# A change to a kernel

A Trainium2 kernel in raw Bass. Each change is traced through the code before it is run; then its result is given, and at the end why.

## The inputs

From the reference program:

~~~python
kernel_name = 'mk_xattn_ffn_d1_seqx_r8_1b0d84'
~~~

The reference program's inputs, by name, type and shape:

~~~text
x: float32 [64, 64, 256]
ctx_2048: float32 [64, 64, 256]
mask_BxSx4224_bf0: bool [64, 64, 528]
L0_xattn_wq: float32 [256, 256]
L0_xattn_wk: float32 [256, 256]
L0_xattn_wv: float32 [256, 256]
L0_xattn_wo: float32 [256, 256]
L0_ffn_router_weight: float32 [32, 256]
L0_ffn_w_gate: float32 [32, 256, 96]
L0_ffn_w_up: float32 [32, 256, 96]
L0_ffn_w_down: float32 [32, 96, 256]
L0_ffn_sw_gate: float32 [256, 512]
L0_ffn_sw_up: float32 [256, 512]
L0_ffn_sw_down: float32 [512, 256]
L0_ffn_sgate_w: float32 [256, 1]
~~~

## The kernel

This version passes the check below. Parts that the changes do not touch are left out, as marked.

~~~python
from contextlib import ExitStack
import numpy as np
import concourse.bass as bass
from concourse import mybir
ALU = mybir.AluOpType
ACT = mybir.ActivationFunctionType
AXIS = mybir.AxisListType
F32 = mybir.dt.float32
F32R = mybir.dt.float32r
BF16 = mybir.dt.bfloat16
F16 = mybir.dt.float16
I32 = mybir.dt.int32
U32 = mybir.dt.uint32
P = 128
D = 256
DC = D // P
SEQ = 64
EXPERTS = 32
# ... lines 19 to 27 left out
def build_xattn_moe(nc, x, ctx_t, wq_t, wk_t, wv, wo_t, router_t, w_gate_up, w_down,
# ... lines 29 to 31 left out
    blocks = tiles // 2
# ... lines 33 to 38 left out
    GT = 4
# ... lines 40 to 57 left out
    with ExitStack() as stack:
        def sb(name, shape, dt=F32):
            return stack.enter_context(nc.sbuf_tensor(name, shape, dt))
# ... lines 61 to 69 left out
            return which[:, n * 2 * D:(n + 1) * 2 * D].rearrange("p (j d) -> p j d", j=2)
        resid = sb("resid", [P, tiles, D])
        (hnt_rounded,) = under(("hnt_rounded", DC * tokens, F32R))
        hnt = sb("hnt", [P, DC, tokens])
        hn_hi = sb("hn_hi", [P, DC, GT * P], F32R)
        (gu_rounded,) = under(("gu_rounded", DC * EXPERTS * 2 * F, F32R))
        w_gu = sb("w_gu", [P, DC, EXPERTS, 2 * F])
        dead_gu = w_gu[:, :, :, :].rearrange("p c e f -> p (c e f)")
        scaled = [dead_gu[:, 1024 + 1024 * n:2048 + 1024 * n].rearrange("p (t d) -> p t d", t=4) for n in range(2)]
        hn_hi_last = gu_rounded[:, 0:DC * GT * P].rearrange("p (c t) -> p c t", c=DC)
        (ws_rounded,) = under(("ws_rounded", DC * 2 * FS, F32R))
        ws_gu = sb("ws_gu", [P, DC, 2 * FS])
# ... lines 82 to 87 stand in the diff
        plain, split = under(("att_plain", 12 * 512, F32), ("att_split", 4 * 512, F32R))
        hn_lo_all = hnt_rounded[:, :].rearrange("p (c t) -> p c t", c=DC)
        ws_lo = ws_rounded[:, :].rearrange("p (c e) -> p c e", c=DC)
        hn_hi_drain = plain_r[:, 3 * 512:5 * 512].rearrange("p (c t) -> p c t", c=DC)
        arena = sb("arena", [P, 8192])
        w_dn = arena[0:F, 0:EXPERTS * D].rearrange("f (e d) -> f e d", e=EXPERTS)
        picked = [arena[:, 2048 * n:2048 * n + 2048].rearrange("p (t k d) -> p t k d", t=2, k=TOP)
                  for n in range(YR)]
        xn, xn_r = by_tile(plain, 0), by_tile(plain_r, 0)
        values = [plain[:, 512 * at:512 * at + 1024].rearrange("p (q d) -> p q d", q=4) for at in (1, 7)]
        ctxt_sb = [by_chunk(plain, 3 + n) for n in range(2)]
        qt, kt = by_chunk(plain, 5), by_chunk(plain, 6)
        keys_of = [plain[:, 0:12 * 512].rearrange("p (n c t) -> p n c t", n=12, c=DC)[:, 3 + u:7:3 - u, :, :]
                   for u in range(2)]
        probs = plain[:, 9 * 512:9 * 512 + 256].rearrange("p (j s k) -> p j s k", j=2, s=2)
        probs_r = plain_r[:, 9 * 512:9 * 512 + 256].rearrange("p (j q) -> p j q", j=2)
        probst = plain[:, 10 * 512:10 * 512 + 256].rearrange("p (j q) -> p j q", j=2)
        xnt_hi, xnt_lo, ctxt_hi, ctxt_lo = (by_chunk(split, n) for n in range(4))
        wd_hi = plain_r[:, 5 * 512:7 * 512].rearrange("p (f d) -> p f d", f=FB)
        wd_lo = [plain_r[:, at:at + D] for at in (11 * 512, 11 * 512 + 256, 9 * 512 + 256, 10 * 512 + 256)]
        act_hi = split[:, 0:FB * 512].rearrange("p (f t) -> p f t", f=FB)
# ... lines 109 to 114 stand in the diff
        arena2 = sb("arena2", [P, 4096])
        w_hi = [by_chunk(w_hi_all, n) for n in range(4)]
        w_lo = [by_chunk(w_lo_all, n) for n in range(4)]
        gt = [arena2[:, 512 * n:512 * n + 512].rearrange("p (s c q) -> p s c q", s=2, c=DC)
              for n in range(2)]
        gu_copy = [hnt[:, s, 0:4 * DC * 2 * F].rearrange("p (q c f) -> p q c f", q=4, c=DC) for s in range(2)]
        dn_copy = act_t[0:F, :, :].rearrange("f b w -> f (b w)").rearrange("f (s q d) -> f s q d", s=2, q=4)
        down_e = [arena2[:, 1024 + 512 * n:1536 + 512 * n].rearrange("p (s d) -> p s d", s=2)
                  for n in range(DOWNS)]
        act_e = [arena2[:, 3072 + 192 * n:3264 + 192 * n].rearrange("p (s f) -> p s f", s=2)
                 for n in range(2)]
        act_e_r = [w_lo_all[:, 1024 + 192 * n:1216 + 192 * n].rearrange("p (s f) -> p s f", s=2)
# ... lines 127 to 151 left out
        logits = sb("logits", [P, tiles, EXPERTS + 1])
# ... lines 153 to 161 left out
        before = sb("before", [P, P], F16)
# ... lines 163 to 178 left out
        slot_no = sb("slot_no", [P, slot_tiles])
        count_ci = sb("count_ci", [EXPERTS, 1], I32)
        padded_ci = sb("padded_ci", [EXPERTS, 2], I32)
        padded_c = sb("padded_c", [EXPERTS, 2])
        last_c = sb("last_c", [EXPERTS, 2])
        ends_c = sb("ends_c", [EXPERTS, 2])
        starts_c = sb("starts_c", [EXPERTS, 2])
        shift_c = sb("shift_c", [EXPERTS, 2])
        meant = sb("meant", [P, 4, TOP])
        meant_both = sb("meant_both", [P, 4, 2, TOP])
        back_to = sb("back_to", [P, 4, 4, 2])
        back = sb("back", [P, slot_tiles], I32)
# ... lines 191 to 198 stand in the diff
        total_view = b_k[0:EXPERTS, 4:5]
        from_view, new_view = b_p[:, 0:columns], b_p[:, columns:2 * columns]
        gt_banks = (b_t, b_p)
        gu_views = [bank[:, 0:4 * F].rearrange("p (s f) -> p s f", s=2) for bank in (b_q, b_o)]
        down_banks = (b_k, b_y)
        act_banks = (b_v, b_s)
        gate_banks, up_banks, sum_banks = (b_q, b_s), (b_v, b_k), (b_y, b_o)
        last_banks = (b_y, b_v, b_o, b_q)
        LAST_ORDER = ((0, 0), (0, 2), (1, 0), (1, 2), (0, 1), (0, 3), (1, 1), (1, 3),
                      *((f, t) for t in range(GT) for f in range(2, FB)))
        drain_gates, drain_ups, drain_sums = (b_k, b_t), (b_v, b_s), (b_o, b_q)
        S = {n: sem(n) for n in (
            "consts", "dve_consts", "no_rows", "shared_w", "expert_w", "down_w",
            "x_stats", "x_moments", "log_ready", "rstd_ready", "h_log_ready", "h_rstd_ready", "xn_ready", "xnt_psum", "xnt_ready", "xnt_lo_ready",
            "w_hi_ready", "w_lo_ready", "wvo_psum", "ctxt_hi_ready", "ctxt_lo_ready", "c_psum", "c_ready",
# ... lines 214 to 220 stand in the diff
            "count_psum", "ends_psum", "table_psum", "route_dve", "route_act", "tables_ready",
            "turned_psum", "gt_ready", "worked_psum", "gate_e_ready", "act_e_ready",
            "act_et_ready", "down_ready",
            "gu_copied", "rounded", "ws_hi_ready", "ws_lo_ready", "hn_hi_ready", "hn_lo_ready", "dn_copied_act", "dn_copied_dve",
            "meant_ready", "meant_both_ready", "back_to_ready", "back_ready",
            "wd_hi_ready", "wd_lo_ready", "act_hi_ready", "act_lo_ready",
            "sg_psum", "su_psum", "silu_ready", "shared_act", "shared_psum", "unit_psum", "shared_added", "sums_scaled",
            "pick_step", "first_gates", "fold_step", "out_done")}
        w_in = [sem(f"{w}_in") for w in ("wq", "wk", "wv", "wo", "router")]
        x_in = [sem(f"x_in{u}") for u in range(2)]
        ctxt_in = [sem(f"ctxt_in{u}") for u in range(2)]
        rows_sent = [sem(f"rows_sent{u}") for u in range(RING)]
# ... lines 233 to 235 left out
        AMID, BEHIND = groups, EARLY
        POOL_CONSTS = 16
        IDENT_MADE = 5
        WARMING = 16
        GATED = 2 * GT
        DVE_CONSTS = 2
        MARK = {"padded": 7, "ends": 11, "from": 30, "gate_den": 32}
        def wait(eng, name, count):
            if count > 0:
                eng.wait_ge(S[name], count)
        def drained(n):
# ... lines 247 to 252 stand in the diff
            return resid[:, t, :]
        def group_of(which, g):
            return which[:, :, GT * P * g:GT * P * g + GT * P]
        def hi_of(g):
            if g == 1:
                return hn_hi_drain
            if g == EARLY + 2:
                return logits_rounded[:, :].rearrange("p (c t) -> p c t", c=DC)
            if g == EARLY + 3:
                return hn_hi_last
            return group_of(hn_lo_all, EARLY - 1) if g == EARLY else hn_hi[:, :, :]
# ... lines 264 to 290 left out
        def load_weight(eng, n):
            w, src = list(zip((*w_att, wr[:, :, :]), (wq_t, wk_t, wv, wo_t, router_t)))[n]
            eng.dma_start(w, src.rearrange("(c p) e -> p c e", p=P)).then_inc(w_in[n], 16)
        block = stack.enter_context(nc.Block())
        @block.sync
        def _(sp):
# ... lines 297 to 347 left out
            def first_rows(pair):
                first = column_of(pair)
                _, values = nc.values_load_multi_w_load_instructions(
                    tile_row[0:1, first:first + sum(8 if mixed(p) else 2 for p in range(pair, pair + 4))],
                    engines=[mybir.EngineType.SP], min_val=0, max_val=EXPERTS * tokens - QUARTER,
                    skip_runtime_bounds_check_because="a tile's first row is a row of an expert's "
                                                      "region, at most its count less a tile on")
# ... lines 355 to 359 left out
            for pair in range(pairs):
# ... lines 361 to 363 left out
                at = rows_at[column_of(pair) - column_of(pair - pair % 4):]
                wait(sp, "turned_psum", pair - RING + 1)
                wait(sp, "back_ready", (pair - RING) // 2 + 1)
                for n in range(2 * P // size):
                    s, q = divmod(n, P // size)
                    sp.dma_start(loaded[size * q:size * q + size, u, s, :].bitcast(F32), sent[bass.ds(at[n], size), :]) \
# ... lines 370 to 457 left out
        def _(act):
# ... lines 459 to 462 left out
            act.copy(ident_r[:, :], ident[:, :]).then_inc(S["rounded"], 1)
            act.copy(xn_r.rearrange("p j (c q) -> p (j c) q", c=DC),
                     ident[:, :].unsqueeze(1).broadcast_to([P, 2 * DC, P])).then_inc(S["rounded"], 1)
            act.copy(probs_r, ident[:, :].unsqueeze(1).broadcast_to([P, 2, P])).then_inc(S["rounded"], 1)
            def weight_hi(n):
                act.wait_ge(w_in[n], 16)
                act.copy(w_hi[n], w_att[n]).then_inc(S["w_hi_ready"], 1)
            def product_hi():
                act.wait_ge(S["wvo_psum"], 1)
                act.copy(w_hi[2].rearrange("p c e -> p (c e)"), b_o[:, :]).then_inc(S["w_hi_ready"], 1)
# ... lines 473 to 489 left out
            def split_act_hi(g, f):
# ... lines 491 to 493 left out
                act.copy(act_hi[:, f, :], act_t[:, f, :]).then_inc(S["act_hi_ready"], 1)
            def split_ws_hi(n):
# ... lines 496 to 498 left out
                act.copy(ws_hi[:, n // 2, piece], ws_gu[:, n // 2, piece]).then_inc(S["ws_hi_ready"], 1)
            def split_hn_hi(g):
                wait(act, "hnt_ready", 2 * g + 2)
# ... lines 502 to 507 left out
                act.copy(hi_of(g), group_of(hnt, g)).then_inc(S["hn_hi_ready"], 1)
# ... lines 509 to 519 left out
            def h_roots(b):
                inverse_roots(1, b, "h_moments_s", "hn_ready", "h_log_ready", "h_rstd_ready")
# ... lines 522 to 525 left out
            def number(b):
                wait(act, "hn_ready", b + 1)
                act.copy(rows[:, b % RING, :, D + 2 * TOP:ROW], place_no[:, 2 * b:2 * b + 2, :]) \
                    .then_inc(S["numbered"], 1)
            def name(b):
                wait(act, "top_idx_ready", b + 1)
                act.activation(rows[:, b % RING, :, D:D + TOP], top_idx[b % 2][:, :, 0:TOP].bitcast(I32),
                               ACT.Identity, bias=one[:, :]).then_inc(S["named_ready"], 1)
            def top_exps(b):
                wait(act, "top_diff_ready", b + 1)
                act.activation(top_exp[:, b % 2, :, :], top_exp[:, b % 2, :, :], ACT.Exp) \
                    .then_inc(S["top_exp_ready"], 1)
            for n in range(-1, blocks + 4):
                if there(n - 1):
                    b = n - 1
                    wait(act, "v_psum", b + 1)
                    for h in range(2):
# ... lines 543 to 553 stand in the diff
                    wait(act, "negmax_ready", b + 1)
                    for j in range(2):
                        last = act.activation(probs[:, j, :, :], scores[:, j, :, :], ACT.Exp,
                                              bias=negmax[:, j:j + 1], accum_out=rowsum[b % 2][:, j:j + 1])
                    last.then_inc(S["probs_ready"], 1)
                if there(n - 3):
                    number(n - 3)
                if n == blocks + 1:
                    act.preload_act_table_set("natural_log_exp_and_others")
                if there(n - 2):
                    h_roots(n - 2)
                if there(n - 3):
                    name(n - 3)
                if there(n - 1):
                    b = n - 1
                    wait(act, "c_psum", b + 1)
                    for h in range(2):
                        last = act.copy(values[b % 2][0:SEQ, h::2, :],
                                        b_y[SEQ * h:SEQ * h + SEQ, :].rearrange("p (j d) -> p j d", j=2))
                    last.then_inc(S["c_ready"], 1)
                if there(n):
                    wait(act, "q_psum", n + 1)
                    act.activation(qt.rearrange("p c t -> p (c t)"), b_q[:, :], ACT.Copy, scale=SCALE) \
                        .then_inc(S["qt_ready"], 1)
                if there(n):
                    wait(act, "k_psum", n + 1)
                    act.copy(kt.rearrange("p c t -> p (c t)"), b_k[:, :]).then_inc(S["kt_ready"], 1)
# ... lines 581 to 586 stand in the diff
                    wait(act, "probst_psum", n)
                    act.copy(probst.rearrange("p j q -> p (j q)"), b_p[:, 0:256]) \
                        .then_inc(S["probst_ready"], 1)
                if there(n):
                    act.wait_ge(ctxt_in[n % 2], 16 * (n // 2 + 1))
                    wait(act, "c_psum", n)
                    act.copy(ctxt_hi, ctxt_sb[n % 2]).then_inc(S["ctxt_hi_ready"], 1)
# ... lines 594 to 599 stand in the diff
                    if n - blocks == 2:
                        wait(act, "shared_psum", 1)
                    if n == blocks:
                        wait(act, "scores_psum", blocks)
                        act.copy(wd_hi, ws_d[:, :, :]).then_inc(S["wd_hi_ready"], 1)
                    for part in drained(n):
                        drain_silu(part)
                if there(n + 1):
                    wait(act, "v_psum", n + 1)
                    wait(act, "xnt_psum", n + 2)
                    act.copy(xnt_hi.rearrange("p c t -> p (c t)"), b_t[:, :]).then_inc(S["xnt_ready"], 1)
                    if n == -1:
                        weight_hi(1)
                        product_hi()
# ... lines 614 to 619 stand in the diff
                    split_hn_hi(0)
                if n == blocks:
                    split_hn_hi(1)
                if 0 <= n - blocks < FB - 1 and (n - blocks) // 2 in SPLIT_GROUPS:
                    for part in drained(n):
                        split_act_hi(part // FB, part % FB)
            for f in (2, 3):
                split_act_hi(1, f)
            wait(act, "logits_ready", blocks)
            act.activation(gate_den[:, GATED:tiles], logits[:, GATED:tiles, EXPERTS], ACT.Exp, scale=-1.0) \
                .then_inc(S["route_act"], 1)
            split_hn_hi(2)
            copied_e = {}
            def experts_to_copy(pair):
                first = column_of(pair)
                _, values = nc.values_load_multi_w_load_instructions(
                    tile_expert[0:1, first:first + 8], engines=[mybir.EngineType.Activation],
                    min_val=0, max_val=EXPERTS - 1,
                    skip_runtime_bounds_check_because="a tile's first row over the rows of a region "
                                                      "is the number of an expert")
                copied_e[pair] = values
            def copy_gate_up(pair, first, end):
# ... lines 642 to 645 left out
                for q in range(first, end):
                    last = act.copy(gu_copy[q // 4][:, q % 4, :, :],
# ... lines 648 to 666 left out
            def expert_gt(pair):
                wait(act, "worked_psum", pair - 1)
                wait(act, "turned_psum", pair + 1)
                act.copy(gt[pair % 2].rearrange("p s c q -> p (s c q)"), gt_banks[pair % 2][:, :]) \
# ... lines 671 to 676 left out
            def copy_down(pair, first):
# ... lines 678 to 681 left out
                for q in (first, first + 1):
                    last = act.copy(dn_copy[:, 1, q, :], w_dn[:, bass.ds(copied_e[pair][4 + q], 1), :]
                                    .rearrange("f e d -> f (e d)"))
                if first == 2:
# ... lines 686 to 725 left out
        def _(pe):
# ... lines 727 to 742 left out
            def shared_products(g, f, bank, first_column, done):
                at = first_column + P * f
                first = f == 0 and first_column == 0
                if first and g == 0:
                    pe.wait_ge(S["ws_lo_ready"], 2 * DC)
                if first:
                    wait(pe, "hn_hi_ready", g + 1)
                last = three_products(bank[:, :], False,
                                      lambda part, c: (ws_hi, ws_lo)[part][:, c, at:at + P],
                                      lambda part, c: (hi_of(g), group_of(hn_lo_all, g))[part][:, c, :],
                                      "hn_lo_ready" if first else None, g + 1)
# ... lines 754 to 812 left out
                    pe.wait_ge(S["w_lo_ready"], n + 1)
                wait(pe, "xnt_ready", b + 1)
                for m in range(DC):
                    last = three_products(bank[:, 256 * m:256 * m + 256], False,
                                          lambda part, c: w[part][:, c, P * m:P * m + P],
                                          lambda part, c: (xnt_hi, xnt_lo)[part][:, c, :],
                                          "xnt_lo_ready", b + 1)
                last.then_inc(S[name], 1)
            def turn_rows(n):
                b = n - 2
                wait(pe, "hn_ready", b + 1)
                wait(pe, "qt_ready", min(n + 1, blocks))
                if n >= blocks:
                    wait(pe, "c_ready", blocks)
                    wait(pe, "hnt_ready", b)
                for c in range(DC):
                    for j in range(2):
                        at = 256 * c + P * j
                        last = pe.transpose(hnt_bank(n)[:, at:at + P].bitcast(F32R),
                                            loaded[:, b % RING, j, P * c:P * c + P], ident_r[:, :])
                last.then_inc(S["hnt_psum"], 1)
            for n in range(-1, blocks + 4):
                if there(n - 1):
                    b = n - 1
                    wait(pe, "ctxt_hi_ready", b + 1)
                    wait(pe, "c_ready", b)
                    if b == 0:
                        pe.wait_ge(S["w_lo_ready"], 4)
                    for j in range(2):
                        last = three_products(
                            b_y[:, 256 * j:256 * j + 256], True,
                            lambda part, c: (ctxt_hi, ctxt_lo)[part][:, c, P * j:P * j + P],
                            lambda part, c: (w_hi[3], w_lo[3])[part][:, c, :],
                            "ctxt_lo_ready", b + 1)
                    last.then_inc(S["c_psum"], 1)
                if there(n):
                    wait(pe, "hnt_ready", n - 2)
                    projection(n, 0, b_q, "q_psum")
                if 0 <= n - blocks < FB:
                    if n == blocks:
                        pe.wait_ge(S["shared_w"], 16 * (DC + 1))
                    if n == blocks + 2:
                        wait(pe, "attended", blocks)
                        split_down(0, drain_sums)
                    for part in drained(n):
                        wait(pe, "silu_ready", part - 1)
                        shared_products(part // FB, part % FB, drain_gates[part % 2], 0, "sg_psum")
                if there(n):
                    wait(pe, "kt_ready", n)
                    projection(n, 1, b_k, "k_psum")
                    if there(n - 2):
                        turn_rows(n)
                if there(n - 1):
                    wait(pe, "probs_ready", n)
                    wait(pe, "pos_read", n - 3)
                    wait(pe, "logits_ready", n - 2)
                    for j in range(2):
                        last = pe.transpose(b_p[:, P * j:P * j + P].bitcast(F32R), probs_r[:, j, :],
# ... lines 871 to 890 left out
                if there(n + 1):
                    b = n + 1
                    if b == 0:
                        pe.wait_ge(w_in[2], 16)
                        pe.wait_ge(w_in[3], 16)
# ... lines 896 to 899 left out
                    for c in range(DC):
                        for j in range(2):
                            at = 256 * c + P * j
                            last = pe.transpose(b_t[:, at:at + P].bitcast(F32R),
# ... lines 904 to 907 left out
                if there(n):
# ... lines 909 to 913 left out
                    for j in range(2):
                        for c in range(DC):
                            for h in range(2):
                                at = P * j + SEQ * h
                                last = pe.matmul(scores[SEQ * h:SEQ * h + SEQ, j, :, :],
                                                 qt[:, c, at:at + SEQ], keys_of[u][:, :, c, at:at + SEQ],
# ... lines 920 to 922 left out
                if there(n - 1):
                    b = n - 1
                    u = b % 2
                    wait(pe, "attended", b)
                    if b == 0:
                        pe.wait_ge(S["w_lo_ready"], 3)
                    wait(pe, "probst_ready", b + 1)
                    wait(pe, "v_ready", b + 1)
                    wait(pe, "c_ready", b + 1)
                    for j in range(2):
                        for h in range(2):
                            part = slice(SEQ * h, SEQ * h + SEQ)
                            last = pe.matmul(b_o[part, 256 * j:256 * j + 256], probst[:, j, part],
                                             values[u][:, 2 * j + h, :], start=True, stop=True,
                                             tile_position=(0, SEQ * h))
# ... lines 938 to 953 stand in the diff
                    u = b % 2
                    wait(pe, "chosen_ready", b + 1)
                    wait(pe, "taken_ready", 2 * b + 1)
                    wait(pe, "pos_read", b)
                    pe.matmul(pos_bank, before[:, :], chosen[u][:, :, :].rearrange("p j e -> p (j e)"),
                              start=True, stop=False)
                    pe.matmul(pos_bank, ones_h[:, :], taken[u][:, :, :].rearrange("p j e -> p (j e)"),
                              start=False, stop=True).then_inc(S["pos_psum"], 1)
            def region_ends():
                pe.wait_ge(S["route_dve"], MARK["padded"])
                wait(pe, "silu_ready", 2 * FB)
                pe.matmul(ends_view, upto[:, :], padded_c[:, :], start=True, stop=True)
# ... lines 966 to 973 left out
            def expert_transpose(pair, signalled=False):
# ... lines 975 to 977 left out
                for s in range(2):
                    for c in range(DC):
                        at = 256 * s + P * c
                        last = pe.transpose(gt_banks[pair % 2][:, at:at + P].bitcast(F32R),
# ... lines 982 to 1005 left out
            def experts_of(pair):
                if mixed(pair):
                    return None
                first = column_of(pair)
                _, values = nc.values_load_multi_w_load_instructions(
                    tile_expert[0:1, first:first + 2], engines=[mybir.EngineType.PE],
                    min_val=0, max_val=EXPERTS - 1,
                    skip_runtime_bounds_check_because="a tile's first row over the rows of a region "
# ... lines 1014 to 1116 left out
        def _(dve):
# ... lines 1118 to 1128 left out
            def weight_lo(n):
                dve.wait_ge(S["w_hi_ready"], n + 1)
                dve.tensor_tensor(w_lo[n], w_att[n], w_hi[n].bitcast(F32), ALU.subtract) \
                    .then_inc(S["w_lo_ready"], 1)
            def product_lo():
                dve.wait_ge(S["w_hi_ready"], 3)
                dve.tensor_tensor(w_lo[2].rearrange("p c e -> p (c e)"), b_o[:, :],
                                  w_hi[2].bitcast(F32).rearrange("p c e -> p (c e)"), ALU.subtract) \
                    .then_inc(S["w_lo_ready"], 1)
            def normalize(b, mo, first, dst, done):
                for j in range(2):
                    last = dve.tensor_scalar(dst[:, j, 0:D], tile_of(2 * b + j), mo[:, j, 0:1],
                                             rstd[:, first + j:first + j + 1], ALU.subtract, ALU.mult)
                last.then_inc(S[done], 1)
            def split_ws_lo(n):
                wait(dve, "ws_hi_ready", n + 1)
                piece = slice(FS * (n % 2), FS * (n % 2) + FS)
                dve.tensor_tensor(ws_lo[:, n // 2, piece], ws_gu[:, n // 2, piece],
                                  ws_hi[:, n // 2, piece].bitcast(F32), ALU.subtract).then_inc(S["ws_lo_ready"], 1)
            def split_hn_lo(g):
                wait(dve, "hn_hi_ready", g + 1)
                wait(dve, "logits_psum", 2 * g + 2)
                dve.tensor_tensor(group_of(hn_lo_all, g), group_of(hnt, g), hi_of(g).bitcast(F32), ALU.subtract) \
                    .then_inc(S["hn_lo_ready"], 1)
            def split_act_lo(g, f):
                wait(dve, "act_hi_ready", split_until(g, f))
                dve.tensor_tensor(act_lo[:, f, :], act_t[:, f, :], act_hi[:, f, :].bitcast(F32), ALU.subtract) \
                    .then_inc(S["act_lo_ready"], 1)
            def split_wd_lo():
                dve.wait_ge(S["wd_hi_ready"], 1)
                for f in range(FB):
                    last = dve.tensor_tensor(wd_lo[f], ws_d[:, f, :], wd_hi[:, f, :].bitcast(F32), ALU.subtract)
# ... lines 1161 to 1166 left out
            def drain_mul(part):
                wait(dve, "silu_ready", part + 1)
                wait(dve, "su_psum", part + 1)
                place = act_t[:, part % FB, :]
                dve.tensor_tensor(place, drain_ups[part % 2][:, :], place, ALU.mult) \
                    .then_inc(S["shared_act"], 1)
            def drain_add(g):
                wait(dve, "shared_psum", g + 1)
                wait(dve, "first_gates", 3)
                for t in range(GT):
                    tile = tile_of(GT * g + t)
                    dve.scalar_tensor_tensor(
                        tile, drain_sums[t // 2][:, 256 * (t % 2):256 * (t % 2) + 256],
                        shared_gate[:, GT * g + t:GT * g + t + 1], tile, ALU.mult, ALU.add) \
                        .then_inc(S["shared_added"], 1)
            def scaled_add(g):
                wait(dve, "sums_scaled", g - BEHIND + 1)
                four = resid[:, GT * g:GT * g + GT, :]
                dve.tensor_tensor(four, four, scaled[g % 2], ALU.add).then_inc(S["shared_added"], GT)
            def shared_add(g):
                wait(dve, "shared_psum", sums_until(g) + 1)
                for t in range(GT):
# ... lines 1189 to 1193 left out
                    dve.scalar_tensor_tensor(
                        tile, view,
                        shared_gate[:, GT * g + t:GT * g + t + 1], tile, ALU.mult, ALU.add) \
                        .then_inc(S["shared_added"], 1)
            def weights_sum(b):
                wait(dve, "top_exp_ready", b + 1)
                wait(dve, "weights_ready", b)
                dve.tensor_reduce(top_sum[:, b % 2, :], top_exp[:, b % 2, :, :], AXIS.X,
                                  ALU.add).then_inc(S["top_sum_ready"], 1)
# ... lines 1203 to 1211 left out
            for n in range(-2, blocks + 5):
                if there(n - 1):
                    wait(dve, "ctxt_hi_ready", n)
                    dve.tensor_tensor(ctxt_lo, ctxt_sb[(n - 1) % 2], ctxt_hi.bitcast(F32), ALU.subtract) \
                        .then_inc(S["ctxt_lo_ready"], 1)
                if there(n):
                    wait(dve, "xnt_ready", n + 1)
                    dve.tensor_tensor(xnt_lo.rearrange("p c t -> p (c t)"), b_t[:, :],
                                      xnt_hi.bitcast(F32).rearrange("p c t -> p (c t)"), ALU.subtract) \
# ... lines 1221 to 1225 left out
                if there(n - 1):
# ... lines 1227 to 1229 left out
                    dve.tensor_reduce(negmax[:, :], scores, AXIS.XY, ALU.max, negate=True) \
                        .then_inc(S["negmax_ready"], 1)
                if there(n - 2):
# ... lines 1233 to 1235 left out
                    for j in range(2):
                        tile = tile_of(2 * b + j)
                        last = dve.scalar_tensor_tensor(tile, b_o[:, 256 * j:256 * j + 256],
                                                        rinv[b % 4][:, j:j + 1], tile, ALU.mult, ALU.add)
                    last.then_inc(S["attended"], 1)
                if there(n - 2):
                    wait(dve, "attended", n - 1)
                    row_stats(n - 2, h_stats, "h_stats_s")
                if n == blocks + 1:
                    wait(dve, "first_gates", 1)
                    dve.tensor_scalar(gate_den[:, 0:GATED], gate_den[:, 0:GATED], 1.0, None, ALU.add) \
# ... lines 1247 to 1252 stand in the diff
                    b = n - 4
                    whole = [P, 2, TOP, EXPERTS]
                    wait(dve, "slot_ready", b)
                    wait(dve, "logits_ready", min(b + 2, blocks))
                    wait(dve, "pos_psum", b + 1)
                    dve.tensor_tensor(slot_prod[:, :, :, :], onehot[:, :, :, :],
                                      pos_view.unsqueeze(2).broadcast_to(whole), ALU.mult) \
                        .then_inc(S["pos_read"], 1)
                if there(n - 2):
                    wait(dve, "hn_ready", n - 2)
                    row_moments(n - 2, h_stats, "h_stats_s", h_moments, "h_moments_s")
                if there(n - 4):
                    weights_inverse(n - 4)
                if there(n - 3):
                    b = n - 3
                    wait(dve, "logits_ready", b + 1)
                    for j in range(2):
                        last = dve.max(top_val[b % 2][:, j, :], logits[:, 2 * b + j, 0:EXPERTS])
# ... lines 1271 to 1273 left out
                    for j in range(2):
                        last = dve.max_index(top_idx[b % 2][:, j, :], top_val[b % 2][:, j, :],
                                             logits[:, 2 * b + j, 0:EXPERTS])
                    last.then_inc(S["top_idx_ready"], 1)
                    wait(dve, "weights_ready", b - 1)
                    dve.tensor_tensor(top_exp[:, b % 2, :, :], top_val[b % 2][:, :, 0:TOP],
                                      top_val[b % 2][:, :, 0:1].broadcast_to([P, 2, TOP]), ALU.subtract) \
                        .then_inc(S["top_diff_ready"], 1)
                if there(n - 4):
                    b = n - 4
                    wait(dve, "pos_read", b + 1)
                    with nc.allow_low_precision(reason="one whole number and zeros"):
                        dve.tensor_reduce(slot[:, 2 * b:2 * b + 2, :], slot_prod[:, :, :, :], AXIS.X,
                                          ALU.add).then_inc(S["slot_ready"], 1)
                if there(n - 4):
                    weights(n - 4)
                if there(n - 2):
# ... lines 1291 to 1297 left out
                    normalize(b, h_moments, 2, rows[:, u, :, :], "hn_ready")
# ... lines 1299 to 1322 left out
                if there(n - 3):
                    b = n - 3
                    wait(dve, "onehot_ready", b + 1)
                    with nc.allow_low_precision(reason="sums of 0 and 1, exact in float16"):
                        dve.tensor_reduce(chosen[b % 2][:, :, :],
                                          onehot[:, :, :, :].rearrange("p t k e -> p t e k"),
                                          AXIS.X, ALU.add).then_inc(S["chosen_ready"], 1)
                if there(n - 1):
                    wait(dve, "probs_ready", n)
                    wait(dve, "attended", n - 4)
                    dve.reciprocal(rinv[(n - 1) % 4][:, :], rowsum[(n - 1) % 2][:, :]) \
                        .then_inc(S["rinv_ready"], 1)
                if there(n - 3):
                    b = n - 3
                    wait(dve, "chosen_ready", b + 1)
                    wait(dve, "taken_ready", 2 * b)
                    dve.tensor_tensor(taken[b % 2][:, 1, :], taken[b % 2][:, 0, :],
                                      chosen[b % 2][:, 0, :], ALU.add).then_inc(S["taken_ready"], 1)
# ... lines 1341 to 1346 stand in the diff
                    split_hn_lo(0)
                if n == blocks:
                    split_wd_lo()
                if n == blocks + 1:
                    split_act_lo(0, 0)
                    split_act_lo(0, 1)
                    split_hn_lo(1)
                if n == blocks + 2:
                    drain_add(0)
                if n == blocks + 3:
                    split_act_lo(1, 0)
                    split_act_lo(1, 1)
# ... lines 1359 to 1374 left out
            n = made_by(dve.tensor_scalar(count_ci[:, :], count_view, region[:, :], float(QUARTER - 1),
                                          ALU.subtract, ALU.add))
# ... lines 1377 to 1382 left out
            made_by(dve.tensor_scalar(last_c[:, 0:1], count_view, float(P), region[:, :], ALU.subtract,
                                      ALU.max))
            made_by(dve.tensor_scalar(last_c[:, 1:2], count_view, float(QUARTER), region[:, :],
                                      ALU.subtract, ALU.max))
            made_by(dve.tensor_copy(padded_c[:, 0:1], padded_ci[:, 0:1]))
            made_by(dve.tensor_tensor(padded_c[:, 1:2], padded_ci[:, 1:2], padded_ci[:, 0:1],
                                      ALU.subtract), "padded")
# ... lines 1390 to 1393 left out
            made_by(dve.tensor_scalar(tile_no[:, wide], slot_no[0:EXPERTS, 0:whole_tiles], lane[:, :],
                                      float(P * whole_tiles), ALU.subtract, ALU.subtract))
            made_by(dve.tensor_scalar(tile_no[:, narrow], slot_no[0:EXPERTS, 0:4 * mixed_tiles], lane[:, :],
                                      QUARTER / P, ALU.subtract, ALU.mult))
            dve.wait_ge(S["ends_psum"], 1)
            made_by(dve.tensor_scalar(ends_c[:, :], ends_view, float(P * whole_tiles), None, ALU.subtract))
            after(made[0])
            n = made_by(dve.tensor_tensor(ends_c[:, 1:2], ends_c[:, 1:2], total_view, ALU.add), "ends")
            after(n)
            n = made_by(dve.tensor_tensor(starts_c[:, :], ends_c[:, :], padded_c[:, :], ALU.subtract))
            after(n)
            n = made_by(dve.tensor_scalar(shift_c[:, :], starts_c[:, :], region[:, :], None, ALU.subtract))
            after(n)
            made_by(dve.tensor_tensor(shift_c[:, 1:2], shift_c[:, 1:2], padded_c[:, 0:1], ALU.subtract))
# ... lines 1408 to 1411 left out
            made_by(dve.tensor_scalar(tile_at[:, wide], tile_no[:, wide], shift_c[:, 0:1], last_c[:, 0:1],
                                      ALU.subtract, ALU.min))
            made_by(dve.tensor_scalar(tile_at[:, narrow], tile_no[:, narrow], shift_c[:, 0:1], last_c[:, 1:2],
                                      ALU.subtract, ALU.min))
            made_by(dve.tensor_scalar(mixed_at[:, narrow], tile_no[:, narrow], shift_c[:, 1:2], last_c[:, 1:2],
                                      ALU.subtract, ALU.min))
# ... lines 1418 to 1423 left out
            made_by(dve.scalar_tensor_tensor(tile_new, tile_at, shift_c[:, 0:1], tile_no,
                                             ALU.add, ALU.subtract))
            n = made_by(dve.scalar_tensor_tensor(mixed_new[:, narrow], mixed_at[:, narrow], shift_c[:, 1:2],
                                                 tile_no[:, narrow], ALU.add, ALU.subtract))
            after(n)
            made_by(dve.tensor_tensor(mixed_at[:, narrow], mixed_at[:, narrow], mixed_here[:, narrow], ALU.mult))
            made_by(dve.scalar_tensor_tensor(tile_new[:, wide], tile_new[:, wide], float(P),
                                             tile_here[:, wide], ALU.add, ALU.mult))
            made_by(dve.scalar_tensor_tensor(tile_new[:, narrow], tile_new[:, narrow], float(QUARTER),
                                             tile_here[:, narrow], ALU.add, ALU.mult))
            n = made_by(dve.scalar_tensor_tensor(mixed_new[:, narrow], mixed_new[:, narrow], float(QUARTER),
                                                 mixed_here[:, narrow], ALU.add, ALU.mult))
            after(n)
            made_by(dve.tensor_tensor(tile_from[:, narrow], tile_from[:, narrow], mixed_at[:, narrow], ALU.add))
            made_by(dve.tensor_tensor(tile_new[:, narrow], tile_new[:, narrow], mixed_new[:, narrow], ALU.add),
# ... lines 1439 to 1457 left out
            for q in range(4):
                last = dve.tensor_scalar(lanes_mixed[quarter(q), :], lanes_after[quarter(q), :],
                                         float(QUARTER * q - F), None, ALU.add)
# ... lines 1461 to 1467 left out
            dve.tensor_scalar(tile_named, expert_of, 1.0, None, ALU.add) \
# ... lines 1469 to 1471 left out
            def owned(place, news, lanes, names):
                return dve.scalar_tensor_tensor(place, news, lanes, names, ALU.is_gt, ALU.mult)
# ... lines 1474 to 1488 left out
            late = slice(GATED, tiles)
            n = made_by(dve.tensor_scalar(gate_den[:, late], gate_den[:, late], 1.0, None, ALU.add))
# ... lines 1491 to 1523 left out
            def back_of(half, step):
                u = 2 * half % RING
                first = 4 * half
                meta = loaded[:, u:u + 2, :, D:ROW].bitcast(F32).rearrange("p u s w -> p (u s) w")
                if step == 0:
# ... lines 1529 to 1531 left out
                    dve.tensor_tensor(meant[:, :, :], meta[:, :, 0:TOP],
                                      tile_owner[:, first:first + 4].unsqueeze(2)
# ... lines 1534 to 1542 left out
                if step == 2:
                    wait(dve, "meant_both_ready", half + 1)
                    dve.tensor_reduce(back_to[:, half % 4, :, :], meant_both[:, :, :, :], AXIS.X, ALU.add) \
                        .then_inc(S["back_to_ready"], 1)
                if step == 3:
                    wait(dve, "back_to_ready", half + 1)
                    dve.tensor_tensor(back[:, first:first + 4], back_to[:, half % 4, :, 1],
                                      slot_no[:, first:first + 4], ALU.max) \
                        .then_inc(S["back_ready"], 1)
            def unit_add(t):
                wait(dve, "unit_psum", t + 1)
                tile = tile_of(GT * AMID + t)
                dve.scalar_tensor_tensor(tile, b_s[:, 0:256], shared_gate[:, GT * AMID + t:GT * AMID + t + 1],
                                         tile, ALU.mult, ALU.add).then_inc(S["shared_added"], 1)
            copied_e = {}
            def experts_to_copy(pair):
                first = column_of(pair)
                _, values = nc.values_load_multi_w_load_instructions(
                    tile_expert[0:1, first:first + 4], engines=[mybir.EngineType.DVE],
                    min_val=0, max_val=EXPERTS - 1,
                    skip_runtime_bounds_check_because="a tile's first row over the rows of a region "
                                                      "is the number of an expert")
                copied_e[pair] = values
            def copy_down(pair, first):
# ... lines 1567 to 1569 left out
                for q in (first, first + 1):
                    last = dve.tensor_copy(dn_copy[:, 0, q, :], w_dn[:, bass.ds(copied_e[pair][q], 1), :]
                                           .rearrange("f e d -> f (e d)"))
                if first == 2:
# ... lines 1574 to 1607 left out
            def fold(i, g):
# ... lines 1609 to 1611 left out
                dve.tensor_tensor(rows_t[:, :, 0:2, :], rows_t[:, :, 0:2, :], rows_t[:, :, 2:4, :], ALU.add) \
                    .then_inc(S["fold_step"], 1)
                wait(dve, "fold_step", 2 * i + 1)
                dve.tensor_tensor(rows_t[:, :, 0, :], rows_t[:, :, 0, :], rows_t[:, :, 1, :], ALU.add) \
# ... lines 1616 to 1618 left out
                dve.tensor_tensor(both, both, rows_t[:, :, 0, :], ALU.add).then_inc(S["pick_step"], 1)
# ... lines 1620 to 1669 left out
~~~

## The check

Each version is built for the chip and then run in the instruction-level simulator with its race detector on. The run must end, and the outputs must be finite and agree with the reference within bounds. A version can fail by a data race, a semaphore race, a deadlock, NaN or inf, wrong values, a read of memory that it has not written, or a refusal by the build. The simulator fills memory that was never written with NaN and refuses most reads of bytes that still belong to an earlier tile.

## Change 1, to the kernel above

~~~diff
--- before.py
+++ after.py
@@ -82,6 +82,7 @@
         ws_hi = sb("ws_hi", [P, DC, 2 * FS], F32R)
         ws_d = sb("ws_d", [P, FB, D])
         wr = sb("wr", [P, DC, EXPERTS + 1])
+        wr_split = sb("wr_split", [P, DC, 2 * (EXPERTS + 1)], F32R)
         ident = sb("ident", [P, P])
         ident_r = sb("ident_r", [P, P], F32R)
         (plain_r,) = under(("att_rounded", 12 * 512, F32R))
@@ -109,6 +110,8 @@
         (w_plain,) = under(("w_plain", 4 * 512, F32))
         (act_rounded,) = under(("act_rounded", FB * 512, F32R))
         act_lo = act_rounded[:, :].rearrange("p (f t) -> p f t", f=FB)
+        turned_parts = [[place[:, at + 512 * n:at + 512 * n + 512].rearrange("p (c t) -> p c t", c=DC) for n in range(2)]
+                        for place, at in ((act_rounded, 0), (plain_r, 512))]
         act_t = sb("act_t", [P, FB, 512])
         w_att = [by_chunk(w_plain, n) for n in range(4)]
         w_hi_all, w_lo_all = under(("w_hi_all", 4 * 512, F32R), ("w_lo_all", 4 * 512, F32R))
@@ -191,8 +194,8 @@
         psum = [stack.enter_context(nc.psum_tensor(f"bank{i}", [P, 512], F32)) for i in range(8)]
         b_t, b_q, b_k, b_v, b_s, b_p, b_o, b_y = psum
         scores = b_s[:, 0:256].rearrange("p (j s k) -> p j s k", j=2, s=2)
-        logit_view = b_p[:, 256:256 + 2 * (EXPERTS + 1)].rearrange("p (j e) -> p j e", j=2)
-        pos_bank = b_p[:, 324:324 + 2 * EXPERTS]
+        logit_view = b_p[:, 256:256 + 4 * (EXPERTS + 1)].rearrange("p (j e) -> p j e", j=2)
+        pos_bank = b_p[:, 388:388 + 2 * EXPERTS]
         pos_view = pos_bank.rearrange("p (j e) -> p j e", j=2)
         count_view = b_q[0:EXPERTS, 0:1]
         ends_view = b_k[0:EXPERTS, 0:2]
@@ -214,7 +217,7 @@
             "q_psum", "qt_ready", "k_psum", "kt_ready", "v_psum", "v_ready",
             "scores_psum", "negmax_ready", "probs_ready", "probst_psum", "probst_ready",
             "o_psum", "rinv_ready", "attended",
-            "h_stats_s", "h_moments_s", "hn_ready", "hnt_psum", "hnt_ready",
+            "h_stats_s", "h_moments_s", "hn_ready", "hnt_psum", "hnt_ready", "hnt_hi_ready", "hnt_lo_ready", "wr_hi_ready", "wr_lo_ready",
             "logits_psum", "logits_ready", "numbered", "named_ready", "breath", "top_val_ready", "top_idx_ready",
             "top_diff_ready", "top_exp_ready", "top_sum_ready", "top_inv_ready", "weights_ready",
             "onehot_ready", "chosen_ready", "taken_ready", "pos_psum", "pos_read", "slot_ready",
@@ -247,6 +250,8 @@
             return range(2 * (n - blocks), 2 * (n - blocks) + 2)
         def hnt_bank(n):
             return b_q if n < blocks else b_y
+        def turned_hi_lo(b):
+            return turned_parts[0 if b < blocks - 2 else 1]
         def there(b):
             return 0 <= b < blocks
         def tile_of(t):
@@ -543,11 +548,6 @@
                         last = act.copy(values[b % 2][SEQ:P, h::2, :],
                                         b_v[SEQ * h:SEQ * h + SEQ, :].rearrange("p (j d) -> p j d", j=2))
                     last.then_inc(S["v_ready"], 1)
-                if there(n - 3):
-                    b = n - 3
-                    wait(act, "logits_psum", b + 1)
-                    wait(act, "pos_psum", b)
-                    act.copy(logits[:, 2 * b:2 * b + 2, :], logit_view).then_inc(S["logits_ready"], 1)
                 if there(n - 1):
                     b = n - 1
                     wait(act, "rinv_ready", b - 1)
@@ -581,6 +581,9 @@
                 if there(n - 2):
                     b = n - 2
                     wait(act, "hnt_psum", b + 1)
+                    wait(act, "logits_psum", b)
+                    act.copy(turned_hi_lo(b)[0], hnt_bank(n)[:, :].rearrange("p (c t) -> p c t", c=DC)) \
+                        .then_inc(S["hnt_hi_ready"], 1)
                     act.copy(hnt[:, :, 256 * b:256 * b + 256],
                              hnt_bank(n)[:, :].rearrange("p (c t) -> p c t", c=DC)).then_inc(S["hnt_ready"], 1)
                 if there(n - 1):
@@ -594,6 +597,7 @@
                 if there(n - 3):
                     top_exps(n - 3)
                 if n == blocks:
+                    wait(act, "logits_ready", GATED // 2)
                     act.activation(gate_den[:, 0:GATED], logits[:, 0:GATED, EXPERTS], ACT.Exp, scale=-1.0) \
                         .then_inc(S["first_gates"], 1)
                 if 0 <= n - blocks < FB:
@@ -614,6 +618,9 @@
                         weight_hi(3)
                 if there(n + 2):
                     x_roots(n + 2)
+                if n == 0:
+                    act.wait_ge(w_in[4], 16)
+                    act.copy(wr_split[:, :, 0:EXPERTS + 1], wr[:, :, :]).then_inc(S["wr_hi_ready"], 1)
                 if 0 <= n - SPLIT_FROM < 2 * DC:
                     split_ws_hi(n - SPLIT_FROM)
                 if n == blocks - 3:
@@ -938,16 +945,20 @@
                     last.then_inc(S["o_psum"], 1)
                 if there(n - 2):
                     b = n - 2
-                    wait(pe, "hnt_ready", b + 1)
+                    wait(pe, "hnt_hi_ready", b + 1)
                     wait(pe, "logits_ready", b)
                     wait(pe, "pos_read", b - 1)
                     if b == 0:
-                        pe.wait_ge(w_in[4], 16)
+                        pe.wait_ge(S["wr_lo_ready"], 1)
+                    first, rest = turned_hi_lo(b)
                     for j in range(2):
-                        at = 256 * b + P * j
                         for c in range(DC):
-                            last = pe.matmul(logit_view[:, j, :], hnt[:, c, at:at + P],
-                                             wr[:, c, :], start=(c == 0), stop=(c == DC - 1))
+                            pe.matmul(logit_view[:, j, :], first[:, c, P * j:P * j + P], wr_split[:, c, :],
+                                      start=(c == 0), stop=False)
+                        wait(pe, "hnt_lo_ready", b + 1)
+                        for c in range(DC):
+                            last = pe.matmul(logit_view[:, j, 0:EXPERTS + 2], rest[:, c, P * j:P * j + P],
+                                             wr_split[:, c, 0:EXPERTS + 2], start=False, stop=(c == DC - 1))
                     last.then_inc(S["logits_psum"], 1)
                 if there(n - 3):
                     b = n - 3
@@ -1247,6 +1258,13 @@
                         .then_inc(S["first_gates"], 1)
                     wait(dve, "first_gates", 2)
                     dve.reciprocal(shared_gate[:, 0:GATED], gate_den[:, 0:GATED]).then_inc(S["first_gates"], 1)
+                if there(n - 3):
+                    b = n - 3
+                    wait(dve, "logits_psum", b + 1)
+                    wait(dve, "pos_psum", b)
+                    dve.tensor_reduce(logits[:, 2 * b:2 * b + 2, :],
+                                      logit_view.rearrange("p j (h e) -> p j e h", h=2), AXIS.X, ALU.add) \
+                        .then_inc(S["logits_ready"], 1)
                 if there(n - 4):
                     weights_sum(n - 4)
                 if there(n - 4):
@@ -1341,6 +1359,18 @@
                     wait(dve, "taken_ready", 2 * b + 1)
                     dve.tensor_tensor(taken[(b + 1) % 2][:, 0, :], taken[b % 2][:, 1, :],
                                       chosen[b % 2][:, 1, :], ALU.add).then_inc(S["taken_ready"], 1)
+                if there(n - 2):
+                    b = n - 2
+                    wait(dve, "hnt_ready", b + 1)
+                    wait(dve, "logits_psum", b)
+                    first, rest = turned_hi_lo(b)
+                    dve.tensor_tensor(rest, hnt[:, :, 256 * b:256 * b + 256], first.bitcast(F32), ALU.subtract) \
+                        .then_inc(S["hnt_lo_ready"], 1)
+                if n == 1:
+                    dve.wait_ge(S["wr_hi_ready"], 1)
+                    dve.tensor_tensor(wr_split[:, :, EXPERTS + 1:2 * (EXPERTS + 1)], wr[:, :, :],
+                                      wr_split[:, :, 0:EXPERTS + 1].bitcast(F32), ALU.subtract) \
+                        .then_inc(S["wr_lo_ready"], 1)
                 if 0 <= n - SPLIT_FROM - 1 < 2 * DC:
                     split_ws_lo(n - SPLIT_FROM - 1)
                 if n == blocks - 2:
~~~

### Trace

1. Hunks, in order.
   - `wr_split`: new SBUF tensor, [128, 2, 66] F32R.
   - `turned_parts`: two pairs of [P, 2, 256] views. One pair is `act_rounded` 0:1024, the other is `plain_r` 512:1536.
   - `logit_view` widens to `b_p` columns 256:388 and `pos_bank` moves to 388:452.
   - Four new semaphores, and the helper `turned_hi_lo`.
   - ACT: the logits copy is removed; a high-part copy, a `logits_ready` wait before `gate_den` and the router high split are added.
   - PE: the logits come from F32R parts.
   - DVE: it gains the logits reduce, `hnt_lo` and the router low split.

2. Space: `wr_split` takes 2*66*4 = 528 bytes per partition. The total cannot be formed because lines are left out, and growth is small. The semaphore list gains four names.

3. Columns: 256+4*33 = 388, so j=0 holds 256:322 and j=1 holds 322:388. `pos_bank` is 388:452, inside the 512 columns of the bank, with no overlap.

4. Is the arithmetic right? `wr_split` columns 0:33 hold the rounded router and 33:66 the remainder. `first` times all 66 gives hi·hi and hi·lo. `rest` times 0:34 adds lo·hi to columns 0..32, and to column 33 it adds lo·lo of expert 0, a legitimate term. The reduce over `"p j (h e) -> p j e h"` sums column e with column 33+e into [P, 2, 33]. Only lo·lo is mostly dropped, which is negligible.

5. Accumulation flags: per j the order is start (c=0), c=1, then two `rest` matmuls with `start=False`. The j=1 start clears bits for the whole bank, as the Trainium skill's PSUM page says, but j=0 has no further matmul and its data stay. Columns 34:66 never see `stop=True`; that page says last_mm has no observable effect. How the simulator treats the narrower stop is not shown; it stays as slight doubt. F32R operands pair with F32R, and output is fp32 with even widths 66 and 34.

6. Router split: ACT at n=0 waits `w_in[4]` and copies wr, incrementing `wr_hi_ready`. DVE at n=1 waits that and writes 33:66, incrementing `wr_lo_ready`. PE at n=2, b=0, waits `wr_lo_ready` 1. All 66 columns are written before the first read, and the high columns are covered transitively.

7. Which memory lies under `turned_parts`? `under` gives aliases of the tensor that follows: `hn_lo_all` is written from `hnt` in place, and `act_lo` from `act_t` likewise. So pair 0 is `act_t` f=0 and 1. `wd_hi` is 1024 wide for `FB` rows of 256, so FB is 4. The first `act_t` writer printed is `drain_silu`, at n=blocks. Pair 0's last block is blocks-3, at n=blocks-1. ACT at n=blocks runs `wait(act, "logits_psum", b)` with b=blocks-2 ahead of `drain_silu`, so PE's reads of blocks-3 are done.

8. Pair 1 is arena slots 1 and 2, exactly `values[0]`. Does a live `values[0]` get overwritten? With even blocks, block blocks-2 is its last user, read by the o matmuls at PE n=blocks-1. The ACT write at n=blocks waits `logits_psum` blocks-2, incremented at PE n=blocks-1 after those matmuls, and the Trainium skill's tensor engine page says MATMULs complete in program order. Block blocks-1 uses `values[1]`, slots 7 and 8. DVE's `rest` write at n=blocks waits the same count. `ctxt_sb` 3,4; `qt` 5; `kt` 6; `probs` 9 and `wd_lo` 9 to 11 miss slots 1 and 2. When the SP queue loads `w_dn` over the arena is in left-out lines; that load cannot be tested here.

9. Reuse of one pair, at b=3, n=5: ACT waits `logits_psum` 3, so PE has read block 2's `first` and `rest`. PE itself waited `hnt_lo_ready` 3, so DVE's read of the old `first` is over too. DVE waits `hnt_ready` 4, incremented after the high copy on ACT's FIFO queue, before reading `first` and `hnt`. At b=0 the counts are zero and nothing is pending.

10. PE no longer waits `hnt_ready` before the logits. Does a bank reuse lose its guard? `hnt_lo_ready` b+1 comes after DVE's wait on `hnt_ready` b+1, so PE has it transitively. Projections into `b_q` keep `wait(pe, "hnt_ready", n - 2)`.

11. New DVE reads of `b_p` against ACT's `probst` copy: the PSUM page counts two readers in one bank and quadrant as a collision. Take n=5. ACT's probst copy (block 4) follows PE transposes that waited `logits_ready` 3, so the reduce of block 2 is finished. The reduce of block 3 waits `logits_psum` 4, which PE issues after `wait(pe, "probst_ready", 5)`. Both sides are closed.

12. Reduce against PE in `b_p`: at DVE n=5, b=2, it waits `logits_psum` 3 and `pos_psum` 2. The next PE writes at n=5 are transposes behind `logits_ready` 3, then logits(3) behind `logits_ready` 3. The pos matmul of block 2 needs `chosen_ready` 3, downstream of the reduce. At the end, b=blocks-1 at n=blocks+2 waits `pos_psum` blocks-1, so pos(blocks-2) is done and pos(blocks-1) needs the onehot that follows. `slot_prod` at n=5, b=1, waits `logits_ready` 3, incremented earlier in the same DVE iteration.

13. Is there a cycle? DVE n's reduce needs PE n-1's logits, which need `hnt_lo` from DVE n-1, which needs ACT n-1's copy of PE n-1's turned rows, fed by `hn_ready` of DVE n-1. ACT n-1's copy waits `logits_psum` n-3, from PE n-2. Every edge goes back or stays earlier in its iteration. pos(n-4) at PE n-1 needs `taken_ready` and `pos_read` from DVE n-1. ACT's `name` at n needs `top_idx_ready` of DVE n, reached after the reduce with no need of ACT's later work.

14. At n=blocks ACT waits `logits_ready` 4 before `gate_den`; DVE gives it at n=6. DVE's `first_gates` wait at blocks+1 sits before its reduce, but count 4 is already reached provided blocks is at least 6, as groups beyond `EARLY+2` suggest. The late gates keep `wait(act, "logits_ready", blocks)`.

15. `logits_ready` now has one incrementer, DVE. `dve.max` waits it, covering the same-engine read after write. `split_hn_lo(0)` at n=blocks-2 overwrites `hnt` group 0, whose DVE reads came at n=2 and 3. `split_hn_lo(1)` waits `logits_psum` 4, which implies the subtracts of blocks 2 and 3 are finished.

16. Operand rules: the reduce has one PSUM input, and the subtracts have two SBUF inputs both starting at partition 0. The subtracts' shapes are [P, 2, 256] or [P, 2, 33].

17. Weighing: no printed line breaks. The riskiest new access is the ACT and DVE write over `values[0]` at n=blocks, closed by `wait(act, "logits_psum", b)` and DVE's matching wait. What remains is the unseen arena load (a race), the space total and the partial stop. The forecast is a pass.

Verdict before the run: it passes the check (chance of passing: 77 in 100).

### Result

The version passed the check. It also gave the right result on a Trainium2 chip.

## Why change 1 passed

A near version failed with a data race:

~~~text
PsumBankConflict: PSUM bank conflict (core 0): DVE READ(bank1) and the earlier Activation READ(bank1) both use PSUM bank 1, partitions 0-31, and nothing orders them: the earlier instruction is Activation instruction #47 and engine DVE is only synchronized with Activation instructions through #46.
Prior Instruction I-3725 : ACT TensorCopy out=[dt.float32@hnt_set:[[8192, 128], [4096, 2], [1, 256]]] in=[dt.float32@bank1_set:[[512, 128], [1, 512]]]  update:S[hnt_ready]++1
[cut]
~~~

From that version to this one:

~~~diff
--- before.py
+++ after.py
@@ -833,5 +833,4 @@
                     wait(pe, "c_ready", blocks)
                     wait(pe, "hnt_ready", b)
-                    wait(pe, "hnt_lo_ready", b)
                 for c in range(DC):
                     for j in range(2):
@@ -856,5 +855,4 @@
                 if there(n):
                     wait(pe, "hnt_ready", n - 2)
-                    wait(pe, "hnt_lo_ready", n - 2)
                     projection(n, 0, b_q, "q_psum")
                 if 0 <= n - blocks < FB:
@@ -958,6 +956,5 @@
                             pe.matmul(logit_view[:, j, :], first[:, c, P * j:P * j + P], wr_split[:, c, :],
                                       start=(c == 0), stop=False)
-                    wait(pe, "hnt_lo_ready", b + 1)
-                    for j in range(2):
+                        wait(pe, "hnt_lo_ready", b + 1)
                         for c in range(DC):
                             last = pe.matmul(logit_view[:, j, 0:EXPERTS + 2], rest[:, c, P * j:P * j + P],
@@ -1365,9 +1362,9 @@
                 if there(n - 2):
                     b = n - 2
-                    wait(dve, "hnt_hi_ready", b + 1)
+                    wait(dve, "hnt_ready", b + 1)
                     wait(dve, "logits_psum", b)
                     first, rest = turned_hi_lo(b)
-                    dve.tensor_tensor(rest, hnt_bank(n)[:, :].rearrange("p (c t) -> p c t", c=DC), first.bitcast(F32),
-                                      ALU.subtract).then_inc(S["hnt_lo_ready"], 1)
+                    dve.tensor_tensor(rest, hnt[:, :, 256 * b:256 * b + 256], first.bitcast(F32), ALU.subtract) \
+                        .then_inc(S["hnt_lo_ready"], 1)
                 if n == 1:
                     dve.wait_ge(S["wr_hi_ready"], 1)
~~~

The easiest place to break is DVE's remainder. ACT reads `hnt_bank(n)` twice, for the high part and for `hnt`. In this version DVE waits `wait(dve, "hnt_ready", b + 1)` and takes its operand from `hnt[:, :, 256 * b:256 * b + 256]`, in SBUF, so it does not read the turned rows' bank at all.

The near version waited `hnt_hi_ready` where this one waits `hnt_ready`, and read `hnt_bank(n)`. The message names DVE's read of bank 1, which is `b_q`, against ACT's copy that updates `hnt_ready`. DVE was synchronized through ACT #46, likely the high copy, and the conflicting read is #47. The deciding rule is in the message and in the Trainium skill's PSUM page: two engines on one bank and quadrant must be ordered, reads against reads included.

The other risk is accumulation. Both `j` groups share `b_p`, and the PSUM page says a start clears the bits of the whole bank in the quadrants written. Here the `rest` matmuls of j=0 come before the start of j=1. The near order started both groups first, so by that page j=0's `rest` products would overwrite its partial sums in columns 0 to 33. The message shown reports only the bank conflict, so that outcome is not shown.

The trace in hindsight. Step 5 closes the accumulation order, and step 9 states the `hnt_ready` wait that also keeps DVE behind ACT's second copy. Step 9 treats it as an SBUF ordering, however: the trace never names the read against read on `b_q`, the fault the near version hit, and step 17 ranks the overwrite of `values[0]` as riskiest instead. Step 11 applies the same bank rule, but to `b_p`.

The doubts on the space total, the narrower stop and the unseen arena load did not fail this run. Step 8 assumed an even block count and step 14 at least 6 blocks; the line setting `tiles` is not printed.

To carry over. When a second engine starts to use a value that another engine is copying out of PSUM, check that it either reads the finished SBUF copy or has its bank read ordered against the other engine's bank reads. When two accumulation groups share a bank and a quadrant, check that each finishes before the next start.
